# A change to a kernel

A Trainium2 kernel in raw Bass. Each change is traced through the code before it is run; then its result is given, and at the end why.

## The inputs

The reference program's inputs, by name, type and shape:

~~~text
x: float32 [8, 256, 256]
ctx_1024: float32 [8, 120, 256]
mask_1x1xSxS2_ik0: int32 [1, 1, 256, 120]
L0_xattn_w_q: float32 [256, 256]
L0_xattn_w_k: float32 [256, 256]
L0_xattn_w_v: float32 [256, 256]
L0_xattn_w_o: float32 [256, 256]
L0_ffn_gate_w: float32 [256, 64]
L0_ffn_shared_gate_w: float32 [256, 1]
L0_ffn_shared_gate_up_w: float32 [256, 1024]
L0_ffn_shared_down_w: float32 [512, 256]
L0_ffn_expert_gate_up_w: float32 [64, 256, 256]
L0_ffn_expert_down_w: float32 [64, 128, 256]
L1_xattn_W_q: float32 [256, 256]
L1_xattn_b_q: float32 [256]
L1_xattn_W_k: float32 [256, 256]
L1_xattn_b_k: float32 [256]
L1_xattn_W_v: float32 [256, 256]
L1_xattn_b_v: float32 [256]
L1_xattn_W_o: float32 [256, 256]
L1_xattn_b_o: float32 [256]
L1_ffn_gate_weight: float32 [32, 256]
L1_ffn_gate_bias: float32 [32]
L1_ffn_w_gate: float32 [32, 256, 128]
L1_ffn_w_up: float32 [32, 256, 128]
L1_ffn_w_down: float32 [32, 128, 256]
L1_ffn_shared_w_gate: float32 [256, 128]
L1_ffn_shared_w_up: float32 [256, 128]
L1_ffn_shared_w_down: float32 [128, 256]
L1_ffn_anchor_w_gate: float32 [16, 256, 64]
L1_ffn_anchor_w_up: float32 [16, 256, 64]
L1_ffn_anchor_w_down: float32 [16, 64, 256]
~~~

## The kernel

This version passes the check below. Parts that the changes do not touch are left out, as marked.

~~~python
import numpy as np
import concourse.bass as bass
from concourse import mybir
from contextlib import ExitStack
F32 = mybir.dt.float32
I32 = mybir.dt.int32
U32 = mybir.dt.uint32
ALU = mybir.AluOpType
ACT = mybir.ActivationFunctionType
AX = mybir.AxisListType
P = 128
D = 256
NT = 16
NB = 8
SK = 120
H = 16
ROW = 280
E0 = 64
CAP = 128
R1 = 32
NA = 16
E1 = R1 + NA
T1 = 128
TA = 32
K0 = 8
K1 = 7
NEW = 24
BIG = 65536.0
SEG = 17
DUM = R1 * SEG
SEG_A = DUM + 1
DUM_A = SEG_A + NA * SEG
BIG1 = 131072.0
OFF = 30000.0
NEG = -3.0e38
EPS = 1e-5
MAGIC = float(0x5F3759DF)
def constants():
# ... lines 39 to 42 left out
    parts = [
# ... lines 44 to 50 left out
        ("step", np.broadcast_to(np.where(j == 0, -1, P * j)[:, :16], (P, 16))),
        ("nb1", np.broadcast_to(BIG1 - P * (SEG * j + (j >= R1))[:, :E1], (P, E1))),
        ("part", p),
        ("pad", np.full((P, 48), NEG)),
    ]
    at, place, cols = 0, {}, []
# ... lines 57 to 61 left out
class Queues:
    def __init__(self):
        self.lists = {e: [] for e in ("pe", "act", "dve", "pool", "sp")}
        self.count = {}
    def put(self, engine, sem, inc, fn, waits):
        q = self.lists[engine]
        for w in waits:
            for tok in (w if isinstance(w, list) else [w]):
                if tok is not None:
                    q.append(("wait", tok))
        self.count[sem] = self.count.get(sem, 0) + inc
        q.append(("do", fn, sem, inc))
        return (sem, self.count[sem])
    def pe(self, fn, *waits):
        return self.put("pe", "pe", 1, fn, waits)
    def act(self, fn, *waits):
        return self.put("act", "act", 1, fn, waits)
    def dve(self, fn, *waits):
        return self.put("dve", "dve", 1, fn, waits)
    def pool(self, fn, *waits):
        return self.put("pool", "pool", 1, fn, waits)
    def dma(self, sem, fn, *waits, engine="sp"):
        return self.put(engine, sem, 16, fn, waits)
    def wait(self, engine, *waits):
        for tok in waits:
            self.lists[engine].append(("wait", tok))
    def register(self, engine, fn, *waits):
        self.wait(engine, *waits)
        self.lists[engine].append(("register", fn))
    def run(self, engine, eng, sems):
        seen = {}
        for item in self.lists[engine]:
            if item[0] == "wait":
                sem, n = item[1]
# ... lines 96 to 100 left out
            elif item[0] == "set":
                eng.preload_act_table_set(item[1])
            else:
                _, fn, sem, inc = item
                fn(eng).then_inc(sems[sem], inc)
def build(nc, a, out):
    place = constants()[1]
    ncst = sum(n for _, n in place.values())
    buf0 = nc.dram_tensor("buf0", [E0 * P, ROW], F32)
    buf1 = nc.dram_tensor("buf1", [(DUM_A + 1) * P, ROW], F32)
    yb0 = nc.dram_tensor("yb0", [2048 * K0, D], F32)
    yb1 = nc.dram_tensor("yb1", [2048 * 6, D], F32)
    yba = nc.dram_tensor("yba", [2048, D], F32)
# ... lines 114 to 116 left out
    with ExitStack() as ctx:
        def sb(name, shape, dt=F32):
            return ctx.enter_context(nc.sbuf_tensor(name, shape, dt))
        PS = ctx.enter_context(nc.psum_tensor("PS", [P, 8, 512], F32))
        C = sb("C", [P, ncst])
        def cst(name):
            o, n = place[name]
            return C[:, o:o + n]
        ident, upper, ones = cst("ident"), cst("upper"), cst("ones")
        X = sb("X", [P, NT, D])
        H2T = sb("H2T", [P, 2, NT * P])
        HR = sb("HR", [P, 4, ROW])
        WS1 = sb("WS1", [P, 768])
        BX = sb("BX", [P, 4, ROW])
        XT = sb("XT", [P, 3, 2, P])
        SL = sb("SL", [P, 2, P])
        AC = sb("AC", [P, 3, P])
        AT = sb("AT", [P, 2, P])
        YT = sb("YT", [P, 3, D])
        DF = sb("DF", [P, 4])
        WC = sb("WC", [P, 8])
        DI = sb("DI", [P, T1 + TA], I32)
        TE = sb("TE", [P, T1 + TA])
        TI = sb("TI", [P, T1 + TA], I32)
        JK = sb("JK", [P, 2, 2, 8])
        SS_ = sb("SS_", [P, 2, 512])
        AS_ = sb("AS_", [P, 4, 512])
        BO = sb("BO", [1, D])
        BQK = sb("BQK", [P, 4])
        GB = sb("GB", [P, R1])
        WR1 = sb("WR1", [P, 2, R1])
        SIG = sb("SIG", [P, NT])
        ST = sb("ST", [P, 4, 2, 6])
        MV = sb("MV", [P, 4, 2, 2])
        NW = sb("NW", [P, 4, 2, 2])
        MX = sb("MX", [P, 3, 8])
        RC = sb("RC", [P, 2, H])
        T2_ = sb("T2_", [P, 4, 64])
        KEY = sb("KEY", [P, 4, 64])
        SUM = sb("SUM", [P, 2, 64])
        M8 = sb("M8", [P, 4, 8])
        G8 = sb("G8", [P, 4, 4, 8])
        GS = sb("GS", [P, 4, 16])
        R8 = sb("R8", [P, 4, 2, 8])
        IX = sb("IX", [P, 4, 8], U32)
# ... lines 162 to 164 left out
        RI = sb("RI", [P, 4, 8], I32)
        K8 = sb("K8", [P, 4, 8])
        Z = sb("Z", [P, ROW])
        TU = sb("TU", [P, T1 + TA], I32)
        PAD = sb("PAD", [P, E1], I32)
        TOT = sb("TOT", [P, E1])
        TIL = sb("TIL", [P, E1])
        CUM = sb("CUM", [P, E1])
        CNT = sb("CNT", [P, 8])
        CMP = sb("CMP", [P, E1])
        R = sb("R", [P, 32768])
        at = [0]
        def reg(n):
            at[0] += n
            return R[:, at[0] - n:at[0]]
        CT = reg(1920).rearrange("p (c n) -> p c n", c=2)
        VA = reg(NB * H * 17).rearrange("p (b h d) -> p b h d", b=NB, h=H)
        AW1 = reg(4 * 512).rearrange("p (w c n) -> p w c n", w=4, c=2)
        KT = reg(1920).rearrange("p (c n) -> p c n", c=2)
        KBD = reg(4 * 960).rearrange("p (s c n) -> p s c n", s=2, c=2)
        AW0 = reg(4 * 512).rearrange("p (w c n) -> p w c n", w=4, c=2)
        YL = reg(3 * 2048).rearrange("p (s n) -> p s n", s=3)
        lo = at[0]
        HH = reg(2 * 512).rearrange("p (s n d) -> p s n d", s=2, n=2)
        HT = reg(2 * 512).rearrange("p (s c t) -> p s c t", s=2, c=2)
        QT = reg(2 * 512).rearrange("p (s c t) -> p s c t", s=2, c=2)
        SM = reg(3 * 960).rearrange("p (s h k) -> p s h k", s=3, h=8)
        PT = reg(4 * 512).rearrange("p (s h t) -> p s h t", s=4, h=4)
        CX = reg(2 * 256).rearrange("p (s d) -> p s d", s=2)
        CXT = reg(2 * 256).rearrange("p (s c t) -> p s c t", s=2, c=2)
        CAPM = reg(2 * SK).rearrange("p (n k) -> p n k", n=2)
        MSK = reg(2 * SK).rearrange("p (n k) -> p n k", n=2).bitcast(I32)
        MF = reg(2 * SK).rearrange("p (n k) -> p n k", n=2)
        BV = reg(D)
        LG = reg(256).rearrange("p (s e) -> p s e", s=4)
        RP = reg(256).rearrange("p (s e) -> p s e", s=4)
        SEL = reg(256).rearrange("p (s e) -> p s e", s=4)
        EQ = reg(12 * R1).rearrange("p (s n) -> p s n", s=2)
# ... lines 203 to 205 left out
        EWR = R[:, lo - 13824:lo + 4608].rearrange("p (s n) -> p s n", s=NEW)
# ... lines 207 to 209 left out
        WA = R[:, 24576:28672].rearrange("p (l n) -> p l n", l=NA)
        WD = R[0:64, 28672:32768].rearrange("p (l n) -> p l n", l=NA)
        YF = R[:, 0:NT * 1536].rearrange("p (s n) -> p s n", s=NT)
        YA = R[:, 24576:24576 + NT * D].rearrange("p (s n) -> p s n", s=NT)
        def ld(sem, dst, src, *waits, engine="sp"):
            return q.dma(sem, lambda e: e.dma_start(dst, src), *waits, engine=engine)
        def chunks(name):
            return a[name].rearrange("(c p) n -> p c n", p=P)
# ... lines 218 to 220 left out
        def x_load(i):
            t_x[i] = ld(f"l_x{i}", X[:, 4 * i:4 * i + 4, :], x_d[:, 4 * i:4 * i + 4, :])
        names = ["wq0", "wk0", "wv0", "wo0", "wq1", "wk1", "wv1", "wo1"]
        def w_load(i):
            t_w[names[i]] = ld("l_" + names[i], (AW1 if i > 3 else AW0)[:, i % 4, :, :], chunks(names[i]))
        w_load(1)
        t_ct = ld("l_ct", CT, chunks("ctxT"))
# ... lines 228 to 248 left out
        t_bq = q.dve(lambda e: e.tensor_scalar(BQK[:, 0:2], BQK[:, 0:2], 0.25, None, ALU.mult), t_small)
        t_z = q.pool(lambda e: e.memset(Z[:, :], 0.0))
        t_kz = q.pool(lambda e: e.memset(KBD, 0.0))
        t_va1 = q.pool(lambda e: e.memset(VA[:, :, :, 16:17], 1.0))
# ... lines 253 to 258 left out
        def clear(kind, flat, r0, n):
            width = flat.shape[2]
            src = Z[:, 0:width].unsqueeze(1).broadcast_to([P, n, width])
            clr[kind].append(q.dma("z_" + kind, lambda e: e.dma_start(flat[:, r0:r0 + n, :], src), t_z, engine="act"))
        later = [("b0", b0f, r, 8) for r in range(0, 64, 8)] + [("y0", y0f, r, 8) for r in range(0, 128, 8)]
        def clear_some(n):
            for _ in range(n):
                if later:
                    clear(*later.pop(0))
        t_dum = [q.dma("z_dum", lambda e, u=u: e.dma_start(buf1[u * P:u * P + P, :], Z[:, :]), t_z, engine="act")
                 for u in (DUM, DUM_A)]
        t = q.dve(lambda e: e.tensor_scalar(MF, MSK, 0.0, None, ALU.is_equal), t_mask)
# ... lines 271 to 274 left out
        def got(key):
            return free.get(key)
        held = {5: False, 7: False}
        def misc():
            while True:
                for bank in (5, 7):
                    if not held[bank]:
                        held[bank] = True
                        return bank, PS[:, bank, 0:256]
                yield
        def give(bank, t):
            free[("M", bank)] = t
            held[bank] = False
        def got_bank(bank):
            return free.get(("M", bank))
# ... lines 290 to 309 left out
        def mm(e, out_, pairs):
            for i, (l, r) in enumerate(pairs):
                m = e.matmul(out_, l, r, start=(i == 0), stop=(i == len(pairs) - 1))
            return m
        def tr2(e, out_, src):
            e.transpose(out_[:, 0:128], src[:, 0:128], ident)
            return e.transpose(out_[:, 128:256], src[:, 128:256], ident)
        def attention(l, t_kz, x_ready, before, route, rows, behind_it):
            wq, wk, wv, wo = ((AW1 if l else AW0)[:, i, :, :] for i in range(4))
            tw = [t_w[names[4 * l + i]] for i in range(4)]
            kt_t = []
            for c in range(2):
                for half in range(2):
# ... lines 323 to 328 left out
                    if l == 0:
                        t = q.act(lambda e, bank=bank, dst=dst: e.copy(dst, PS[:, bank, 0:480]), t)
                    else:
                        t = q.act(lambda e, bank=bank, dst=dst, c=c: e.activation(
                            dst, PS[:, bank, 0:480], ACT.Identity, bias=BQK[:, 2 + c:3 + c]), t, t_small)
# ... lines 334 to 337 left out
            def prepare(b):
                s = b % 2
                while l and 2 * b + 1 not in xc_t:
                    yield
                h_t[b] = []
                yield from layernorm([2 * b, 2 * b + 1], s, lambda i: HH[:, s, i, :],
                                     [x_ready(2 * b), x_ready(2 * b + 1), got(("HH", s, 0)), got(("HH", s, 1))],
                                     h_t[b])
                while b > 1 and (4 * b - 5, 1) not in s_t:
                    yield
                for h in range(8):
                    kb_t[b] = q.dma(f"kb{s}", lambda e, h=h: e.dma_start(
                        KBD[16 * h:16 * h + 16, s, :, h * SK:h * SK + SK],
                        KT[16 * h:16 * h + 16, :, b * SK:b * SK + SK]), kt_t, t_kz, got(("KBD", s)))
# ... lines 352 to 366 left out
                for c in range(2):
# ... lines 368 to 373 left out
                    if l == 0:
                        t = q.act(lambda e, c=c, m=m: e.activation(
                            QT[:, s, c, :], m, ACT.Copy, scale=0.25), t, got(("QT", s)))
                    else:
                        t = q.act(lambda e, c=c, m=m: e.activation(
                            QT[:, s, c, :], m, ACT.Identity, bias=BQK[:, c:c + 1], scale=0.25),
# ... lines 380 to 389 left out
                if l == 0:
                    t = q.dve(lambda e: e.tensor_copy(dst, src), t, t_va1)
                else:
                    t = q.dve(lambda e: e.tensor_tensor(
                        dst, src, BV[0:SK, :].rearrange("p (h d) -> p h d", h=H), ALU.add), t, t_small, got("VA"))
# ... lines 395 to 397 left out
            def scores(u, half):
                n, c = u // 2, u % 2
                b, s = n // 2, (n // 2) % 2
                while b not in qt_t:
                    step()
                w = (2 * u + half) % 3
                s_t[u, half] = q.pe(lambda e: e.matmul(
                    psum_scores(u, half),
                    QT[:, s, c, (n % 2) * P:(n % 2) * P + P],
                    KBD[:, s, c, half * 480:half * 480 + 480].rearrange("p (h k) -> p h k", h=4),
                    start=True, stop=True), qt_t[b], kb_t[b], got(("S", w)))
                free[("QT", s)] = free[("KBD", s)] = s_t[u, half]
            def psum_scores(u, half):
                return PS[:, (2 * u + half) % 3, :].rearrange("p (h k) -> p h k", k=P)[:, :, 0:SK]
            def cap(u, half):
                n, z = u // 2, u % 3
                s_t[u, half] = q.dve(lambda e: e.scalar_tensor_tensor(
                    out=SM[:, z, 4 * half:4 * half + 4, :], in0=psum_scores(u, half), scalar=-1.0e9,
                    in1=CAPM[:, n % 2, :].unsqueeze(1).broadcast_to([P, 4, SK]),
                    op0=ALU.max, op1=ALU.min), s_t[u, half], t_cap, got(("SM", z)))
                free[("S", (2 * u + half) % 3)] = s_t[u, half]
            def highest(u, half):
                z, hs = u % 3, slice(4 * half, 4 * half + 4)
                src = SM[:, z, hs, :] if l == 0 else psum_scores(u, half)
                mx_t[u, half] = q.dve(lambda e: e.tensor_reduce(
                    MX[:, z, hs], src, AX.X, ALU.max, negate=True), s_t[u, half], got(("MX", z)))
            def exps(u, half):
                z = u % 3
                src = SM[:, z, 4 * half:4 * half + 4, :] if l == 0 else psum_scores(u, half)
                for i in range(4):
                    h = 4 * half + i
                    t = q.act(lambda e, h=h, i=i: e.activation(
                        SM[:, z, h, :], src[:, i, :], ACT.Exp, bias=MX[:, z, h:h + 1]), mx_t[u, half],
                        got(("SM", z)) if l else None)
                ex_t[u, half] = t
                free[("MX", z)] = t
                if l:
                    free[("S", (2 * u + half) % 3)] = t
            def turn(u, half):
                z = u % 3
                def go(e):
                    for i in range(4):
                        m = e.transpose(PS[0:SK, 3 + half, i * P:i * P + P], SM[:, z, 4 * half + i, :], ident)
                    return m
                pt_t[u, half] = q.pe(go, ex_t[u, half], got(("PT", half)))
                free[("SM", z)] = pt_t[u, half]
            def turned(u, half):
                r = 2 * (u % 2) + half
                src = PS[0:SK, 3 + half, :].rearrange("p (h t) -> p h t", h=4)
                if l == 1 and half == 1:
                    t = q.dve(lambda e: e.tensor_copy(PT[0:SK, r, :, :], src), pt_t[u, half], got(("PTS", r)))
                else:
                    t = q.act(lambda e: e.copy(PT[0:SK, r, :, :], src), pt_t[u, half], got(("PTS", r)))
                free[("PT", half)] = pt_t[u, half] = t
            def values(u):
                n, c = u // 2, u % 2
                b = n // 2
                def go(e):
                    for i in range(8):
                        h = 8 * c + i
                        m = e.matmul(PS[:, 6, h * 17:h * 17 + 17], PT[0:SK, 2 * (u % 2) + i // 4, i % 4, :],
                                     VA[0:SK, b, h, :], start=True, stop=True)
                    return m
                t = q.pe(go, pt_t[u, 0], pt_t[u, 1], v_t[b], got("O"))
                free[("PTS", 2 * (u % 2))] = free[("PTS", 2 * (u % 2) + 1)] = t
                free["VA"] = c_t[n] = t
            def divide(n):
                s = n % 2
                O = PS[:, 6, 0:272].rearrange("p (h d) -> p h d", h=H)
                t = q.dve(lambda e: e.reciprocal(RC[:, s, :], O[:, :, 16]), c_t[n])
                t = q.dve(lambda e: e.tensor_tensor(
                    CX[:, s, :].rearrange("p (h d) -> p h d", h=H), O[:, :, 0:16],
                    RC[:, s, :].unsqueeze(2).broadcast_to([P, H, 16]), ALU.mult), t, got(("CX", s)))
                free["O"] = c_t[n] = t
                active.append(finish(n))
            def finish(n):
# ... lines 474 to 485 left out
                bank, m = yield from misc()
                def go(e):
                    pairs = [(CXT[:, s, k, :], wo[:, k, :]) for k in range(2)]
                    if l == 1:
                        pairs.append((ones[0:1, :], BO[0:1, :]))
                    return mm(e, m, pairs)
                t = q.pe(go, t, tw[3], got_bank(bank), t_small if l else None)
                free[("CXT", s)] = t
                yield
# ... lines 495 to 501 left out
            def behind(ns):
                for n in ns:
                    while n > 3 and (n - 4) not in hr_left:
                        yield
                made = []
                yield from layernorm(ns, 2 + (ns[0] // 2 + (ns[0] == NT - 1)) % 2, lambda i: HR[:, ns[i] % 4, 0:D],
                                     [x_t[n] for n in ns] + [got(("HR", n % 4)) for n in ns], made)
                for n, t in zip(ns, made):
                    h2_t[n] = t
                    active.append(per_tile(n))
# ... lines 512 to 527 left out
            def step():
                for g in list(active):
                    try:
                        next(g)
                    except StopIteration:
                        active.remove(g)
            NU = 2 * NT
            LEAD = 9
            def main(u, slot):
                here, v, ahead = 0 <= u < NU, u - 1, 0 <= u + 1 < NU
                if slot == 0:
                    if ahead:
                        scores(u + 1, 0)
                    if here:
                        cap(u, 0) if l == 0 else highest(u, 0)
                elif slot == 1:
                    if 0 <= u - 2 < NU:
                        values(u - 2)
                    if here:
                        highest(u, 0) if l == 0 else exps(u, 0)
                elif slot == 2:
                    if 0 <= v < NU:
                        turn(v, 0)
                    if here:
                        if l == 0:
                            cap(u, 1)
                            exps(u, 0)
                        else:
                            highest(u, 1)
                elif slot == 3:
# ... lines 558 to 562 left out
                    if here:
                        highest(u, 1) if l == 0 else exps(u, 1)
                elif slot == 4:
                    if 0 <= v < NU:
                        turned(v, 1)
                    if 0 <= u - 2 < NU and u % 2:
                        divide((u - 2) // 2)
                    if here and l == 0:
                        exps(u, 1)
            for u in range(-LEAD, NU + 2):
                if u % 4 == (-LEAD) % 4 and (u + LEAD) // 4 < NB:
                    active.append(prepare((u + LEAD) // 4))
                for slot in range(6):
# ... lines 576 to 615 left out
        def position(n, width, sel):
            bank, m = yield from misc()
            PO = m[:, 0:width]
            t = q.pe(lambda e: mm(e, PO, [(upper, sel), (ones, SUM[:, n % 2, 0:width])]),
                     sel_t[n], sum_t[n], got_bank(bank))
            yield
            return t, bank, PO
        def rows0(n):
# ... lines 624 to 638 left out
            for k in range(K0):
                free[("HR", n % 4)] = q.dma(f"sc{n % 4}", lambda e, k=k: e.indirect_dma_start(
                    out=buf0[:, :], out_offset=bass.IndirectOffsetOnAxis(
                        ap=RI[:, n % 4, k:k + 1].bitcast(U32), axis=0),
                    in_=HR[:, n % 4, :], in_offset=None, bounds_check=E0 * P - 1, oob_is_err=False),
                    t, w_t[n], clr["b0"][-1], engine="pool")
        def matches(i, scalar, *waits):
            s = i % 2
# ... lines 647 to 657 left out
        def put_back(i, t, idx_t, w_tok, yb, bound):
            s = i % 3
            t = q.act(lambda e: e.activation(YT[:, s, :], PS[:, 4 + i % 2, 0:256], ACT.Copy, scale=WC[:, i % 8:i % 8 + 1]),
                      t, w_tok, got(("YT", s)))
            free[("Y", i % 2)] = free[("WC", i % 8)] = t
            free[("YT", s)] = q.dma(f"yt{s}", lambda e: e.indirect_dma_start(
                out=yb[:, :], out_offset=bass.IndirectOffsetOnAxis(ap=DI[:, i:i + 1].bitcast(U32), axis=0),
                in_=YT[:, s, :], in_offset=None, bounds_check=bound, oob_is_err=False),
                t, idx_t, engine="pool")
            return free[("YT", s)]
        def shared(nchunk, gate, up, down, w_tok, add, ybanks, before):
# ... lines 669 to 702 left out
        def barrier_banks():
            return [v for k, v in free.items() if v and (k == "O" or isinstance(k, tuple) and k[0] in (
                "S", "PT", "M", "shg", "shy", "T", "GU", "Y", "T2"))]
        attention(0, t_kz, lambda n: t_x[n // 4], iter(()), route0, rows0, lambda x_t: iter(()))
# ... lines 707 to 713 left out
        def e0_load(i):
            s = (i + 10) % NEW
            t1 = ld(f"ew{s}", EWR[:, s, 0:512].rearrange("p (c n) -> p c n", c=2),
                    a["egu"][i].rearrange("(c p) n -> p c n", p=P), a_done if 8 <= i < NEW else None, k_done if 14 <= i < NEW else None, got(("EW", s)))
            return [t1, ld(f"ew{s}", EWR[:, s, 512:768], a["ed"][i])]
        ew_t = {i: e0_load(i) for i in range(NEW)}
        def add0(n, bank, t):
            return q.dve(lambda e: e.scalar_tensor_tensor(
                out=X[:, n, :], in0=PS[:, bank, 0:256], scalar=SIG[:, n:n + 1], in1=X[:, n, :],
                op0=ALU.mult, op1=ALU.add), t, got(("SIG", n)))
# ... lines 724 to 729 left out
        def bx_load(i, buf, *waits):
            return ld(f"bx{i % 4}", BX[:, i % 4, :], buf[i * P:i * P + P, :], *waits,
                      got(("BXp", i % 4)), got(("BXd", i % 4)))
        def stage_a(i, bx_t, scalar, *waits):
            s = i % 2
            t = q.pe(lambda e: tr2(e, PS[:, s, 0:256], BX[:, i % 4, 0:D]), bx_t[i], got(("T", s)))
            free[("BXp", i % 4)] = t
            t = q.dve(lambda e: e.tensor_copy(XT[:, i % 3, :, :], PS[:, s, 0:256].rearrange("p (c t) -> p c t", c=2)),
                      t, got(("XT", i % 3)))
            free[("T", s)] = t
            return t, matches(i, scalar, bx_t[i], *waits)
# ... lines 741 to 743 left out
        for i in range(E0 + 3):
# ... lines 745 to 748 left out
            if 0 <= i - 1 < E0:
                j = i - 1
                s = j % 2
                def go(e, j=j, s=s):
                    for o in range(2):
                        m = mm(e, PS[:, 2 + s, o * P:o * P + P],
                               [(EWR[:, (j + 10) % NEW, k * 256 + o * P:k * 256 + o * P + P], XT[:, j % 3, k, :])
                                for k in range(2)])
                    return m
                t = q.pe(go, xt_t[j], ew_t[j], got(("GU", s)))
                free[("XT", j % 3)] = t
                t1 = q.act(lambda e, s=s: e.activation(SL[:, s, :], PS[:, 2 + s, 0:P], ACT.Silu), t, got(("SL", s)))
# ... lines 761 to 764 left out
            if 0 <= i - 3 < E0:
# ... lines 766 to 771 left out
                sp0.append(put_back(j, t, mt_t[j][1], mt_t[j][0], yb0, 2048 * K0 - 1)
                           if j else put_back(j, t, [mt_t[j][1], clr["y0"][-1]], mt_t[j][0], yb0, 2048 * K0 - 1))
                if j + NEW < E0:
                    ew_t[j + NEW] = e0_load(j + NEW)
# ... lines 776 to 782 left out
        def y_add():
            loads = {}
            def load(n):
                loads[n] = ld(f"yl{n % 3}", YL[:, n % 3, :], yv[n * P:n * P + P, :], scat_y0, got(("YL", n % 3)))
            for n in range(3):
                load(n)
            for n in range(NT):
                yl = YL[:, n % 3, :]
                add = q.dve if n < 3 and n != 1 else q.pool
                t = add(lambda e, yl=yl: e.tensor_tensor(
                    yl[:, 0:1024], yl[:, 0:1024], yl[:, 1024:2048], ALU.add), loads[n])
                for w in (512, 256):
                    t = add(lambda e, yl=yl, w=w: e.tensor_tensor(
                        yl[:, 0:w], yl[:, 0:w], yl[:, w:2 * w], ALU.add), t)
                t = add(lambda e, yl=yl, n=n: e.tensor_tensor(
                    X[:, n, :], X[:, n, :], yl[:, 0:256], ALU.add), t, x0_done)
                free[("YL", n % 3)] = t
                xc_t[n] = t
                if n + 3 < NT:
                    load(n + 3)
                for _ in range(7):
                    yield
            for g in (4, 5):
                w1_load(g, [free[("YL", i)] for i in range(3)] + e0_done, "sp")
        x0_done = sh_t
        t_sum1 = q.dve(lambda e: e.memset(SUM[:, :, :], 0.0))
        sum_t.clear()
        sum_t[0] = t_sum1
        free.pop(("SUM", 0), None)
        free.pop(("SUM", 1), None)
        pos_t = {}
        def route1(n):
            s, z = n % 4, n % 2
            hr = HR[:, n % 4, :]
            bank, m = yield from misc()
            t = q.pe(lambda e: mm(
                e, m[:, 0:R1], [(H2T[:, k, n * P:n * P + P], WR1[:, k, :]) for k in range(2)]),
                h2T_t[n], t_small, got_bank(bank))
            td = q.act(lambda e: e.copy(hr[:, 264:272], cst("d1")[:, 8 * n:8 * n + 8]), got(("HR", n % 4)))
            sco, scb, mk = T1_[:, s, 0:R1], T2_[:, s, 0:R1], KEY[:, s, 0:40]
            idf, gs = hr[:, 256:264], GS[:, s, 0:10]
            yield
            t = q.act(lambda e: e.activation(sco, m[:, 0:R1], ACT.Exp, scale=-1.0), t)
            give(bank, t)
            tk = q.dve(lambda e: e.tensor_copy(mk[:, R1:40], cst("pad")[:, 0:8]))
            yield
            t = q.dve(lambda e: e.tensor_scalar(sco, sco, 1.0, None, ALU.add), t)
            yield
            t_sco = q.dve(lambda e: e.reciprocal(sco, sco), t)
            yield
            t_scb = q.dve(lambda e: e.tensor_tensor(scb, sco, GB[:, :], ALU.add), t_sco)
            yield
            for g in range(4):
                tg = q.dve(lambda e, g=g: e.max(G8[:, s, g, :], scb[:, 8 * g:8 * g + 8]), t_scb)
            yield
            t = q.dve(lambda e: e.tensor_tensor(GS[:, s, 0:4], G8[:, s, :, 0], G8[:, s, :, 1], ALU.add), tg, t_gs)
            yield
            tm = q.dve(lambda e: e.max(M8[:, s, :], gs), t)
            yield
            t = q.dve(lambda e: e.tensor_copy(R8[:, s, 0, 0:2], M8[:, s, 0:2]), tm, t_r8)
            yield
            t = q.dve(lambda e: e.match_replace(RP[:, s, 0:10], R8[:, s, 0, :], gs, -1.0e38), t)
            yield
            t = q.dve(lambda e: e.tensor_tensor(CNTG[:, s, :], RP[:, s, 0:4], GS[:, s, 0:4], ALU.is_equal), t)
            yield
            t = q.dve(lambda e: e.scalar_tensor_tensor(
                out=mk[:, 0:R1].rearrange("p (g k) -> p g k", g=4),
                in0=CNTG[:, s, :].unsqueeze(2).broadcast_to([P, 4, 8]), scalar=-1.0e30,
                in1=scb.rearrange("p (g k) -> p g k", g=4), op0=ALU.mult, op1=ALU.add), t)
            yield
            tm = q.dve(lambda e: e.max(M8[:, s, :], mk), t, tk)
            yield
            t = q.dve(lambda e: e.tensor_copy(R8[:, s, 1, 0:6], M8[:, s, 0:6]), tm)
            ti = q.dve(lambda e: e.max_index(IX[:, s, :], M8[:, s, :], mk), tm)
            yield
            t = q.dve(lambda e: e.match_replace(RP[:, s, 16:56], R8[:, s, 1, :], mk, -2.0e38), t)
            tc = q.dve(lambda e: e.tensor_copy(idf[:, 0:6], IX[:, s, 0:6]), ti, got(("HR", n % 4)))
            ta = q.dve(lambda e: e.tensor_scalar(AX1[:, s, :], IX[:, s, 0:1], 1, None,
                                                 ALU.logical_shift_right), ti)
            yield
            ts = q.dve(lambda e: e.tensor_tensor(
                SEL[:, s, 0:R1], RP[:, s, 16:16 + R1], mk[:, 0:R1], ALU.not_equal), t)
            tc2 = q.dve(lambda e: e.tensor_copy(SC1[:, s, 4:5], AX1[:, s, :]), ta)
            eq = EQ[:, z, :].rearrange("p (k e) -> p k e", k=6)
            t = q.dve(lambda e: e.tensor_tensor(
                eq, idf[:, 0:6].unsqueeze(2).broadcast_to([P, 6, R1]),
                cst("iota")[:, 0:R1].unsqueeze(1).broadcast_to([P, 6, R1]), ALU.is_equal), tc)
            yield
            sel_t[n] = [ts, q.dve(lambda e: e.tensor_scalar(
                SEL[:, s, R1:E1], cst("iota")[:, 0:NA], SC1[:, s, 4:5], None, ALU.is_equal), tc2)]
            t = q.dve(lambda e: e.tensor_tensor(
                eq, eq, sco.unsqueeze(1).broadcast_to([P, 6, R1]), ALU.mult), t)
            tc3 = q.dve(lambda e: e.tensor_scalar(idf[:, 6:7], SC1[:, s, 4:5], float(R1), None, ALU.add), tc2)
            yield
            t = q.dve(lambda e: e.tensor_reduce(EW8[:, s, 0:6], eq, AX.X, ALU.add), t)
            tc4 = q.dve(lambda e: e.memset(idf[:, 7:8], -1.0))
            tw_ = q.dve(lambda e: e.memset(hr[:, 278:280], 0.1))
            yield
            t2 = q.dve(lambda e: e.tensor_reduce(SC1[:, s, 1:2], EW8[:, s, 0:6], AX.X, ALU.add), t)
            yield
            t2 = q.dve(lambda e: e.tensor_scalar(SC1[:, s, 1:2], SC1[:, s, 1:2], 1e-20, None, ALU.add), t2)
            yield
            t2 = q.dve(lambda e: e.reciprocal(SC1[:, s, 2:3], SC1[:, s, 1:2]), t2)
            yield
            t2 = q.dve(lambda e: e.tensor_scalar(
                hr[:, 272:278], EW8[:, s, 0:6], SC1[:, s, 2:3], 0.2, ALU.mult, ALU.mult), t2)
            w_t[n] = [tc, tc3, tc4, t2, tw_, td, ts, h2T_t[n], h2_t[n]]
        def rows1(n):
            s, w = n % 4, n % 2
            t, bank, PO = yield from position(n, E1, SEL[:, s, 0:E1])
            t2 = q.dve(lambda e: e.tensor_tensor(T2_[:, s, 0:E1], cst("nb1"), PO, ALU.subtract), t)
            give(bank, t2)
            sum_t[n + 1] = q.dve(lambda e: e.tensor_tensor(
                SUM[:, 1 - w, 0:E1], SUM[:, w, 0:E1], SEL[:, s, 0:E1], ALU.add), sel_t[n], sum_t[n], t)
            yield
            t = q.dve(lambda e: e.tensor_tensor(KEY[:, s, 0:E1], SEL[:, s, 0:E1], T2_[:, s, 0:E1], ALU.mult), t2)
            yield
            t = q.dve(lambda e: e.max(K8[:, s, :], KEY[:, s, 0:E1]), t)
            yield
            t = q.dve(lambda e: e.tensor_scalar(
                RI[:, s, :], K8[:, s, :], -1.0, BIG1, ALU.mult, ALU.add), t, got(("HR", s)))
            for k in range(K1):
                free[("HR", s)] = q.dma(f"sd{s}", lambda e, k=k: e.indirect_dma_start(
                    out=buf1[:, :], out_offset=bass.IndirectOffsetOnAxis(
                        ap=RI[:, s, k:k + 1].bitcast(U32), axis=0),
                    in_=HR[:, s, :], in_offset=None, bounds_check=(DUM_A + 1) * P - 1, oob_is_err=False),
                    t, w_t[n], engine="pool")
        w1_t = {}
        def w1_load(g, waits, engine, first=0, n=4):
            es = slice(4 * g + first, 4 * g + first + n)
            for k in range(2):
                for o, nm in enumerate(("w1g", "w1u")):
                    ld(f"w1_{g}", W1[:, es, k * 256 + o * P:k * 256 + o * P + P],
                       a[nm][es, k * P:k * P + P, :].rearrange("e p n -> p e n"), waits, engine=engine)
            w1_t[g] = ld(f"w1_{g}", W1[:, es, 512:768], a["w1d"][es].rearrange("e p n -> p e n"), engine=engine)
        def wa_load(g, waits, engine):
            ls = slice(4 * g, 4 * g + 4)
            for k in range(2):
                for o, nm in enumerate(("wag", "wau")):
                    ld(f"wa_{g}", WA[:, ls, k * P + o * 64:k * P + o * 64 + 64],
                       a[nm][ls, k * P:k * P + P, :].rearrange("l p n -> p l n"), waits, engine=engine)
            w1_t["a", g] = ld(f"wa_{g}", WD[:, ls, :], a["wad"][ls].rearrange("l p n -> p l n"), engine=engine)
        def add1(n, bank, t):
            return q.dve(lambda e: e.tensor_tensor(X[:, n, :], PS[:, bank, 0:256], X[:, n, :], ALU.add), t)
        sg1 = WS1[:, 0:256].rearrange("p (c n) -> p c n", c=2)
        su1 = WS1[:, 256:512].rearrange("p (c n) -> p c n", c=2)
        def tail(x_t):
            while NT - 1 not in x_t:
                yield
            old = [v for k, v in free.items() if isinstance(k, tuple) and k[0] in ("KBD", "CXT", "KT", "YL")] + [free["VA"]]
            for g in range(4):
                w1_load(g, old, "sp")
            yield from shared(1, lambda k, i: sg1[:, k, :], lambda k, i: su1[:, k, :], lambda i: WS1[:, 512:768],
                              t_small, add1, (4, 6), lambda: [v for v in barrier_banks() if v not in misc_now()])
        def misc_now():
            return [free.get(("M", b)) for b in (5, 7)]
        CNTG = sb("CNTG", [P, 4, 4])
        q.lists["act"].append(("set", "natural_log_exp_and_others"))
        attention(1, t_kz, lambda n: xc_t[n], y_add(), route1, rows1, tail)
        scat1 = [free[("HR", i)] for i in range(4)]
        clear_some(100)
        PO = PS[:, 7, 0:E1]
        t = q.pe(lambda e: mm(e, PO, [(ones, SUM[:, 0, 0:E1])]), sum_t[NT], got_bank(7))
        tt = q.dve(lambda e: e.tensor_copy(TOT[:, :], PO), t)
        free[("M", 7)] = tt
        hh_done = [free[("HH", i, j)] for i in range(2) for j in range(2)]
        PADF = R[:, lo + E1 * 16:lo + E1 * 17]
        t = q.dve(lambda e: e.tensor_tensor(PADF[:, :], TOT[:, :], cst("nb1"), ALU.subtract), tt, hh_done)
        t_pad = q.dve(lambda e: e.tensor_scalar(PAD[:, :], PADF[:, :], BIG1, None, ALU.add), t)
        CM3 = R[:, lo:lo + E1 * 16].rearrange("p (e j) -> p e j", j=16)
        t = q.dve(lambda e: e.tensor_tensor(
            CM3, TOT[:, :].unsqueeze(2).broadcast_to([P, E1, 16]),
            cst("step").unsqueeze(1).broadcast_to([P, E1, 16]), ALU.is_gt), tt, hh_done)
        t_done = t = q.dve(lambda e: e.tensor_reduce(TIL[:, :], CM3, AX.X, ALU.add), t)
        part, two = cst("part"), []
        for i, (es, top, first, dummy) in enumerate(((slice(0, R1), R1 - 1, 0, DUM), (slice(R1, E1), NA - 1, SEG_A, DUM_A))):
            two.append([es, top, first, dummy, CNT[:, 4 * i:4 * i + 4],
                        q.dve(lambda e, es=es: e.tensor_tensor_scan(
                            CUM[:, es], ones[:, 0:es.stop - es.start], TIL[:, es], 0.0, ALU.mult, ALU.add), t)])
        for v in two:
            es, c = v[0], v[4]
            t = q.dve(lambda e, es=es, c=c: e.tensor_scalar(
                CMP[:, es], CUM[:, es], part, 0.0, ALU.is_le, ALU.add, accum_out=c[:, 0:1]), v[5])
            v.append(q.dve(lambda e, es=es, c=c: e.scalar_tensor_tensor(
                out=PADF[:, es], in0=CUM[:, es], scalar=part, in1=TIL[:, es], op0=ALU.is_le, op1=ALU.mult,
                accum_out=c[:, 1:2]), v[5], t_pad))
            v.append(t)
        t_tab = []
        for es, top, first, dummy, c, _, t_ex, t_n in two:
            t = q.dve(lambda e, c=c: e.tensor_scalar(
                c[:, 2:3], c[:, 0:1], float(SEG), c[:, 1:2], ALU.mult, ALU.subtract), t_ex, t_n)
            t = q.dve(lambda e, c=c, first=first: e.tensor_scalar(
                c[:, 2:3], c[:, 2:3], part, float(first), ALU.add, ALU.add), t)
            t_tab.append(q.dve(lambda e, c=c, dummy=dummy: e.tensor_scalar(
                c[:, 2:3], c[:, 2:3], float(dummy), None, ALU.min), t))
            t_tab.append(q.dve(lambda e, c=c, top=top: e.tensor_scalar(
                c[:, 3:4], c[:, 0:1], float(top), None, ALU.min), t_n))
        q.wait("pe", *barrier_banks())
        NTL = T1 + TA
        def tiles(e):
            for o, col in ((0, 3), (NTL, 2)):
                e.matmul(PS[:, 0, o:o + T1], CNT[:, col:col + 1].broadcast_to([P, P]), ident, start=True, stop=True)
                m = e.matmul(PS[:, 0, o + T1:o + NTL], CNT[:, col + 4:col + 5].broadcast_to([P, P]), ident[:, 0:TA],
                             start=True, stop=True)
            return m
        t = q.pe(tiles, t_tab)
        t_tu = q.dve(lambda e: e.tensor_copy(TU[:, :], PS[:, 0, NTL:2 * NTL]), t)
        t_ti = q.dve(lambda e: e.tensor_copy(TI[:, :], PS[:, 0, 0:NTL]), t)
        t_te = q.dve(lambda e: e.tensor_copy(TE[:, 0:T1], PS[:, 0, 0:T1]), t)
        t_te = q.dve(lambda e: e.tensor_scalar(TE[:, T1:NTL], PS[:, 0, T1:NTL], float(R1), None, ALU.add), t)
        pad_t = {}
        def pad(x):
            def go(e):
                r = e.value_load(PAD[0:1, x:x + 1], min_val=0, max_val=DUM_A * P)
                return e.dma_start(buf1[bass.ds(r, P), :], Z[:, :])
            pad_t[x] = q.dma(f"pad{x % 8}", go, t_pad, t_z)
        for x in range(8):
            pad(x)
        a1_done = [v for k, v in free.items() if isinstance(k, tuple) and k[0] in (
            "SM", "PTS", "CXT", "CX", "QT", "KBD", "HH", "HT", "YL", "KT")] + [free["VA"], t_done] + t_tab
        sh1_t = free["shared"]
        q.wait("sp", *a1_done)
        q.wait("act", *a1_done)
        q.wait("pe", t_tu, t_ti, t_te, *barrier_banks())
        bx_t, xt_t, mt_t, ac_t, at_t, sp1 = {}, {}, {}, {}, {}, []
        reg_v, reg_u = {}, {}
        def width(i):
            return P if i < T1 else 64
        def bx1_load(i):
            q.register("sp", lambda e: reg_u.update({i: e.value_load(TU[0:1, i:i + 1], min_val=0, max_val=DUM_A)}), t_tu)
            def go(e):
                return e.dma_start(BX[:, i % 4, :], buf1.rearrange("(u p) r -> u p r", p=P)[
                    bass.ds(reg_u[i], 1), :, :].rearrange("a p r -> (a p) r"))
            last = i if i < R1 else R1 - 1
            if i >= T1:
                last = R1 + min(i - T1, NA - 1)
            bx_t[i] = q.dma(f"bx{i % 4}", go, t_tu, scat1, t_dum, [pad_t[x] for x in range(last + 1)],
                            got(("BXp", i % 4)), got(("BXd", i % 4)))
        for i in range(4):
            bx1_load(i)
        yv1 = yb1.rearrange("(t k) d -> t (k d)", k=6)
        yf_t, xf_t = {}, {}
        def yf_load(n):
            yf_t[n] = ld(f"yf{n}", YF[:, n, :], yv1[n * P:n * P + P, :], routed_done)
        def yf_add(n):
            yl = YF[:, n, :]
            t = q.dve(lambda e: e.tensor_tensor(yl[:, 0:768], yl[:, 0:768], yl[:, 768:1536], ALU.add), yf_t[n])
            t1 = q.dve(lambda e: e.tensor_tensor(X[:, n, :], X[:, n, :], yl[:, 512:768], ALU.add), t, sh1_t)
            t2 = q.dve(lambda e: e.tensor_tensor(yl[:, 0:256], yl[:, 0:256], yl[:, 256:512], ALU.add), t)
            xf_t[n] = q.dve(lambda e: e.tensor_tensor(X[:, n, :], X[:, n, :], yl[:, 0:256], ALU.add), t1, t2)
        for i in range(NTL + 3):
            if i < NTL:
                q.register("pe", lambda e, i=i: reg_v.update({i: e.value_load(
                    TI[0:1, i:i + 1], min_val=0, max_val=(R1 if i < T1 else NA) - 1)}))
                xt_t[i], mt_t[i] = stage_a(i, bx_t, TE[:, i:i + 1], t_te)
                if i + 4 < NTL:
                    bx1_load(i + 4)
                if i + 8 < E1:
                    pad(i + 8)
                if i in (0, 3, 6, 9):
                    w1_load(6 + i // 6, a1_done, "act", 2 * (i // 3 % 2), 2)
                if i in (30, 42, 54, 66):
                    wa_load((i - 30) // 12, a1_done, "act")
            if 0 <= i - 1 < NTL:
                j = i - 1
                s = j % 2
                w = width(j)
                def go(e, j=j, s=s, w=w):
                    r = reg_v[j]
                    src = W1 if j < T1 else WA
                    for k in range(2):
                        m = e.matmul(PS[:, 2 + s, 0:2 * w], XT[:, j % 3, k, :],
                                     src[:, bass.ds(r, 1), k * 2 * w:(k + 1) * 2 * w].rearrange("p a n -> p (a n)"),
                                     start=(k == 0), stop=(k == 1))
                    return m
                t = q.pe(go, xt_t[j], w1_t[min(j // 4, 7)] if j < T1 else [w1_t["a", g] for g in range(4)], got(("GU", s)))
                free[("XT", j % 3)] = t
                t1 = q.act(lambda e, s=s, w=w: e.activation(SL[:, s, 0:w], PS[:, 2 + s, 0:w], ACT.Silu), t,
                           got(("SL", s)))
                t = q.dve(lambda e, s=s, w=w: e.tensor_tensor(
                    AC[:, s, 0:w], SL[:, s, 0:w], PS[:, 2 + s, w:2 * w], ALU.mult), t1, got(("AC", s)))
                free[("GU", s)] = free[("SL", s)] = t
                ac_t[j] = t
            if 0 <= i - 2 < NTL:
                j = i - 2
                s = j % 2
                w = width(j)
                t = q.pe(lambda e, s=s, w=w: e.transpose(PS[0:w, 6 + s, 0:P], AC[:, s, 0:w], ident), ac_t[j],
                         got(("T2", s)))
                free[("AC", s)] = t
                t = q.act(lambda e, s=s, w=w: e.copy(AT[0:w, s, :], PS[0:w, 6 + s, 0:P]), t, got(("AT", s)))
                free[("T2", s)] = t
                at_t[j] = t
            if 0 <= i - 3 < NTL:
                j = i - 3
                s = j % 2
                w = width(j)
                def go(e, j=j, s=s, w=w):
                    src = W1[:, bass.ds(reg_v[j], 1), 512:768] if j < T1 else WD[:, bass.ds(reg_v[j], 1), :]
                    return e.matmul(PS[:, 4 + s, 0:256], AT[0:w, s, :], src.rearrange("p a n -> p (a n)"),
                                    start=True, stop=True)
                t = q.pe(go, at_t[j], got(("Y", s)))
                free[("AT", s)] = t
                free["E1"] = t
                yb, bound = (yb1, 2048 * 6 - 1) if j < T1 else (yba, 2047)
                sp1.append(put_back(j, t, mt_t[j][1], mt_t[j][0], yb, bound))
                if j == T1 - 1:
                    routed_done = [t] + sp1[-3:]
            n = (i - T1 - 4) // 2
            if i - T1 - 4 >= 0 and i % 2 == 0 and n < NT:
                yf_load(n)
                if n >= 2:
                    yf_add(n - 2)
        yva = yba.rearrange("(n p) d -> p n d", p=P)
        last = [free["E1"]] + sp1[-3:]
        ya_t = [ld(f"ya{g}", YA[:, 4 * g:4 * g + 4, :], yva[:, 4 * g:4 * g + 4, :], last) for g in range(4)]
        for n in range(NT - 2, NT):
            yf_add(n)
        for g in range(4):
            ns = slice(4 * g, 4 * g + 4)
            t = q.dve(lambda e, ns=ns: e.tensor_tensor(X[:, ns, :], X[:, ns, :], YA[:, ns, :], ALU.add),
                      ya_t[g], [xf_t[n] for n in range(4 * g, 4 * g + 4)])
            t_out = ld("out", out_d[:, ns, :], X[:, ns, :], t, engine="act")
        q.wait("act", t_out)
        sems = {name: ctx.enter_context(nc.semaphore("s_" + name)) for name in q.count}
        block = ctx.enter_context(nc.Block())
        @block.sync
        def _(e):
            q.run("sp", e, sems)
        @block.gpsimd
        def _(e):
            q.run("pool", e, sems)
        @block.scalar
        def _(e):
            q.run("act", e, sems)
        @block.vector
        def _(e):
            q.run("dve", e, sems)
        @block.tensor
        def _(e):
            q.run("pe", e, sems)
def kernel(**inputs):
    import concourse.bacc as _bacc
    from concourse.bass_utils import run_bass_kernel_spmd as _run
    g = {k: np.asarray(v) for k, v in inputs.items()}
    c = np.ascontiguousarray
    arrays = {
        "x": g["x"],
        "cst": constants()[0],
        "ctxT": c(g["ctx_1024"].reshape(NB * SK, D).T),
        "mask": c(g["mask_1x1xSxS2_ik0"].reshape(256, SK)),
        "wq0": c(g["L0_xattn_w_q"].T), "wk0": c(g["L0_xattn_w_k"].T),
        "wv0": c(g["L0_xattn_w_v"].T), "wo0": c(g["L0_xattn_w_o"].T),
        "wq1": g["L1_xattn_W_q"], "wk1": g["L1_xattn_W_k"],
        "wv1": g["L1_xattn_W_v"], "wo1": g["L1_xattn_W_o"],
        "bqk": np.concatenate([g["L1_xattn_b_q"].reshape(2, P).T, g["L1_xattn_b_k"].reshape(2, P).T], 1),
        "bv": g["L1_xattn_b_v"], "bo": g["L1_xattn_b_o"],
        "gate0": np.concatenate([g["L0_ffn_gate_w"], g["L0_ffn_shared_gate_w"]], 1),
        "sgu0": g["L0_ffn_shared_gate_up_w"], "sd0": g["L0_ffn_shared_down_w"],
        "egu": g["L0_ffn_expert_gate_up_w"], "ed": g["L0_ffn_expert_down_w"],
        "gate1": c(g["L1_ffn_gate_weight"].T), "gbias": g["L1_ffn_gate_bias"],
        "w1g": g["L1_ffn_w_gate"], "w1u": g["L1_ffn_w_up"], "w1d": g["L1_ffn_w_down"],
        "sg1": g["L1_ffn_shared_w_gate"], "su1": g["L1_ffn_shared_w_up"], "sd1": g["L1_ffn_shared_w_down"],
        "wag": g["L1_ffn_anchor_w_gate"], "wau": g["L1_ffn_anchor_w_up"], "wad": g["L1_ffn_anchor_w_down"],
    }
    nc = _bacc.Bacc("TRN2", target_bir_lowering=False, num_devices=1)
    feed, args = {}, {}
    for name, v in arrays.items():
        v = np.ascontiguousarray(v)
        feed["in_" + name] = v
        args[name] = nc.dram_tensor("in_" + name, v.shape, mybir.dt.from_np(v.dtype), kind="ExternalInput").ap()
    out = nc.dram_tensor("out_0", (NB, 256, D), F32, kind="ExternalOutput").ap()
    build(nc, args, out)
    r = _run(nc, [feed], core_ids=[0])
    return r.results[0]["out_0"]
~~~

## The check

Each version is built for the chip and then run in the instruction-level simulator with its race detector on. The run must end, and the outputs must be finite and agree with the reference within bounds. A version can fail by a data race, a semaphore race, a deadlock, NaN or inf, wrong values, a read of memory that it has not written, or a refusal by the build. The simulator fills memory that was never written with NaN and refuses most reads of bytes that still belong to an earlier tile.

## Change 1, to the kernel above

~~~diff
--- before.py
+++ after.py
@@ -991,13 +991,13 @@
         t_te = q.dve(lambda e: e.tensor_copy(TE[:, 0:T1], PS[:, 0, 0:T1]), t)
         t_te = q.dve(lambda e: e.tensor_scalar(TE[:, T1:NTL], PS[:, 0, T1:NTL], float(R1), None, ALU.add), t)
         pad_t = {}
-        def pad(x):
+        def pad(x, engine="sp"):
             def go(e):
                 r = e.value_load(PAD[0:1, x:x + 1], min_val=0, max_val=DUM_A * P)
                 return e.dma_start(buf1[bass.ds(r, P), :], Z[:, :])
-            pad_t[x] = q.dma(f"pad{x % 8}", go, t_pad, t_z)
-        for x in range(8):
-            pad(x)
+            pad_t[x] = q.dma(f"pad{x % 16}", go, t_pad, t_z, engine=engine)
+        for x in range(16):
+            pad(x, "sp" if x < 8 else "act")
         a1_done = [v for k, v in free.items() if isinstance(k, tuple) and k[0] in (
             "SM", "PTS", "CXT", "CX", "QT", "KBD", "HH", "HT", "YL", "KT")] + [free["VA"], t_done] + t_tab
         sh1_t = free["shared"]
@@ -1037,8 +1037,10 @@
                 xt_t[i], mt_t[i] = stage_a(i, bx_t, TE[:, i:i + 1], t_te)
                 if i + 4 < NTL:
                     bx1_load(i + 4)
-                if i + 8 < E1:
-                    pad(i + 8)
+                if i < 16:
+                    pad(16 + i, "act" if i % 2 else "sp")
+                if i >= 32 and i % 5 == 0 and 32 + (i - 35) // 5 < E1:
+                    pad(32 + (i - 35) // 5)
                 if i in (0, 3, 6, 9):
                     w1_load(6 + i // 6, a1_done, "act", 2 * (i // 3 % 2), 2)
                 if i in (30, 42, 54, 66):
~~~

### Trace

1. The diff, hunk by hunk.
   - `pad` gains an `engine` argument. Its semaphore goes from `pad{x % 8}` to `pad{x % 16}`.
   - The first loop issues 16 pads, 0..7 on sp and 8..15 on act. Each reads `PAD[0:1, x:x+1]` and `Z`, and writes 128 rows of `buf1`.
   - In the tile loop, `pad(i + 8)` is removed. Trips 0..15 issue pad 16+i, on act for odd i and on sp for even i.
   - Trips from 32 on with `i % 5 == 0` issue pad 32+(i-35)//5 on sp.

2. Is every pad issued once? The first loop gives 0..15 and trips 0..15 give 16..31. The first multiple of 5 at or above 32 is i=35, giving x=32. Then i=40 gives 33, i=75 gives 40 and i=110 gives 47. At i=115 the value 48 fails `< E1`, since E1 is 48. All 48 pads appear exactly once.

3. Does every load find its token when the queue is built? Before the loop, `bx1_load(0..3)` needs `pad_t[0..3]`. At trip 0, `bx1_load(4)` needs 0..4 and 0..15 exist. At trip 12, `bx1_load(16)` needs `pad_t[16]`, made at trip 0. At trip 27 the load of tile 31 needs pad 31, made at trip 15. At trip 124, `bx1_load(128)` needs `last = 32`, and at trip 139, tile 143 needs 47. Pad 47 came at trip 110. No key is missing and no load waits for a pad queued behind it on sp.

4. Are the new operands legal on act? `value_load` reads `PAD`, which dve writes under `t_pad`; `Z` is written under `t_z`. `put` places both waits ahead of the function on whichever engine is chosen. The Trainium skill's DMA page treats plain DMAs from SP and ACT alike as hardware-generated. One `[128, 280]` destination needs nothing special, and no SBUF is added.

5. Can pads collide in `buf1`? Segment x starts at row 128*(17x + (x>=32)). A pad starts at the segment base plus the count, which is at most 2048, and covers 128 rows. It therefore ends within 17*128 = 2176 rows of the base. Segments stay disjoint, and dummy rows belong to `DUM` and `DUM_A`. Moving engines does not create an overlap of these rows.

6. Can act and sp block each other? Initial act pads wait only on `t_pad` and `t_z`, from dve and pool. Odd pads in the loop wait on the same two. Preceding act work for tile i-2 depends on earlier pads and loads only. For example, pad 17 is needed first by `bx1_load(17)` at trip 13, while on act it sits at trip 1. No cycle is seen.

7. The semaphores need values. Pads x, x+16 and x+32 now share one. On `pad0`, pad 0 reaches 16, pad 16 reaches 32 and pad 32 reaches 48. Pad 16 is queued on sp after `bx1_load(0)` waited for `(pad0, 16)`, so pad 0 has fully landed. On `pad8`, pad 8 runs from act and pad 24 from sp at trip 8. sp waited for `pad_t[8]` when it issued load 8 at trip 4, so that pair is ordered. Pad 40 at trip 75 follows the sp wait for pad 24 at trip 20. Pad 33 likewise follows the sp wait for pad 17.

8. The semaphores of the odd pads below 8 now serve two queues. Pad 1 is issued on sp with target `(pad1, 16)`. Pad 17 is issued on act at trip 1 with target `(pad1, 32)`. What makes act know that pad 1 has landed, or that sp has passed its `>= 16` wait? The printed act list beforehand is pads 8..15, `q.wait("act", *a1_done)`, and the trip-0 `w1_load(6, a1_done, "act", 0, 2)`. `a1_done` holds attention slots, `free["VA"]`, `t_done` and `t_tab`; no pad token is in it. The pad itself adds only `t_pad, t_z`.

9. Does work on tile 1 order it indirectly? `stage_a(1)` puts a transpose on pe and a copy on dve. The Silu for tile 0 is queued on act at trip 1 but after pad 17, since the `i < NTL` block comes first. That path cannot help. `matches` is partly left out; an act instruction in it waiting for `bx_t[1]` would order pad 17 after the sp wait. No printed line shows one, and the name `("BXd", i % 4)` hints at dve as reader.

10. A middle case checks the pattern. Pad 21 is put on act at trip 5. The last printed act Silu before it is tile 3's, queued at trip 4. That tile's load followed the sp waits for pads 0..3 only. Pad 5 uses the same `pad5`, and sp's `>= 16` wait for it belongs to load 5. Again nothing printed orders act behind that wait.
    By contrast pad 25 on act shares `pad9` with pad 9, also on act. The sp wait for `(pad9, 16)` is still not ordered before pad 25 by the printed lines, and being on one queue gives no completion order.

11. The consequence: pads 1 and 17 can be in flight together on `pad1`. The Trainium skill's DMA page says that engines post separate +1 increments, and that two in-flight DMAs sharing a semaphore can satisfy a wait before the earlier one has landed. The sp wait for 16 in `bx1_load(1)` can be met by a mixture of increments. Stale `buf1` rows would follow, but the ambiguous wait comes first.

12. Weighing: coverage, addresses, tokens and queue cycles close. The odd pads moved to act reuse semaphores whose earlier user and waiter are on sp, for pad 17 with no printed ordering. The escape is an act instruction hidden in `matches`. The forecast is a semaphore race, first at pads 1 and 17 on `pad1`.

Verdict before the run: it fails with a semaphore race (chance of passing: 30 in 100).

### Result

The version failed with a semaphore race.

~~~text
SemaphoreRace: SP (I-23207) waits for semaphore $184 s_pad1 >= 16, which can be met by SP (I-686) (incremented it to 16) and also by Activation (I-7781) (incremented it to 32): on hardware the wait may pass after either.
~~~

## Trying a fix

Step 8 found this fault. SP (I-23207) is the wait for `s_pad1 >= 16`; SP (I-686) is pad 1, counting to 16, and Activation (I-7781) is pad 17, counting to 32. Every pad must wait for its predecessor on the semaphore, which also covers steps 9 and 10.

~~~diff
--- before.py
+++ after.py
@@ -996,5 +996,5 @@
                 r = e.value_load(PAD[0:1, x:x + 1], min_val=0, max_val=DUM_A * P)
                 return e.dma_start(buf1[bass.ds(r, P), :], Z[:, :])
-            pad_t[x] = q.dma(f"pad{x % 16}", go, t_pad, t_z, engine=engine)
+            pad_t[x] = q.dma(f"pad{x % 16}", go, t_pad, t_z, pad_t.get(x - 16), engine=engine)
         for x in range(16):
             pad(x, "sp" if x < 8 else "act")
~~~

Pad 17 now follows the full completion of pad 1, so its increments are ordered after those that the SP wait counted; the same holds for all pads 16 to 47. The first 16 receive None, which `put` skips. Predecessors are queued earlier and need no later pad, so no cycle appears. No semaphore or memory is added. What remains is a second fault hidden by the first, such as one in the act queue's left-out parts. Chance of passing: 88 in 100.

The patched version passed the check.

The run confirms that the patched version passes the check; it was not run on a chip. The patch cures the fault. "Every pad must wait for its predecessor" is too wide: the even pads 16 to 30, and pads 32 to 47, already followed sp's waits for theirs, so the added wait is needed only among the odd pads 17 to 31 on act. What it gives up is any overlap between one of those and its predecessor.

## Why change 1 failed

The deciding rule is the check's, for DMAs on one semaphore: an increment that a `>=` wait does not count has to be ordered after that wait, or after the increments that the wait counted. The patch supplies the second order.

Before the change every pad ran on sp with `x % 8`. Pad i+8 was queued at trip i, for i up to 31 after sp had waited for pad i, so sp's program order protected the pads that the change later moved to act.

A chip could be harmed. The DMA page says two DMAs in flight on one semaphore can fill a count before the earlier has landed, so tile 1 could load rows pad 1 has not yet written. Whether the timing ever allows it is not run.

The trace in hindsight. The forecast was right, by the real cause. Step 8 decided it, and step 11 names the semaphore and the wait that the message prints.

Step 12 is false in "reuse semaphores whose earlier user and waiter are on sp". That holds for pads 17, 19, 21 and 23. The earlier users of 25, 27, 29 and 31 are pads 9, 11, 13 and 15, queued on act, as step 10 says of pad 9.

Steps 9 and 12 left a doubt resting on the left-out `matches`. The result settles that no instruction there orders pad 17 behind sp's wait. The message does not name the further pairs, such as that on `pad9`. In the patched version they still share a semaphore, but each later pad waits for the earlier one to complete.

To carry over. When some DMAs of a rotating semaphore family move to another issuing engine, check for each reuse that the new issuer is ordered after the earlier user's wait or after its full completion, which the old single queue may have supplied through its own program order.
